# A change to a kernel

A Trainium2 kernel in Tile for eight cores. Each change is traced through the code before it is run; then its result is given, and at the end why.

## The inputs

From the reference program:

~~~python
kernel_name = 'mk_decoder_preln_d1_seqx_r4_23ee3c'
~~~

The reference program's inputs, by name, type and shape, before any split over the cores:

~~~text
x: bfloat16 [4, 512, 512]
ctx_512: bfloat16 [4, 512, 128]
L0_attn_weight_qkv: bfloat16 [3072, 512]
L0_attn_weight_proj: bfloat16 [512, 2048]
L0_ffn_gate_w: bfloat16 [8, 512]
L0_ffn_w1: bfloat16 [8, 352, 512]
L0_ffn_w2: bfloat16 [8, 352, 512]
L0_ffn_w3: bfloat16 [8, 512, 352]
L0_ffn_sw1: bfloat16 [704, 512]
L0_ffn_sw2: bfloat16 [704, 512]
L0_ffn_sw3: bfloat16 [512, 704]
~~~

## The kernel

This version passes the check below.

~~~python
from contextlib import ExitStack
from itertools import chain, islice
import numpy as np
import concourse.bass as bass
from concourse import mybir
from concourse.libnrt import PhysicalAddress, get_dma_mask_from_physical, logical_to_physical_core_id
F32 = mybir.dt.float32
BF = mybir.dt.bfloat16
I32 = mybir.dt.int32
ALU = mybir.AluOpType
ACT = mybir.ActivationFunctionType
AX = mybir.AxisListType
POOL = mybir.EngineType.Pool
GROUPS = [list(range(8))]
EPS = 1e-5
SC = 1.0 / float(np.sqrt(128.0))
XSC = 0.25
MAGIC = 0x5F1FFFF9
SEED_C, SEED_D = 0.703952253, 2.38924456
NB = 11
NS = 6
REC_LO, REC_HI = float(np.exp(-60.0)), float(np.exp(40.0))
def input_shard_spec():
    b = ("core_a", "core_b")
    return {
        "x": (b, None, None),
        "ctx_512": (b, None, None),
        "L0_attn_weight_qkv": ("hbm", None),
        "L0_attn_weight_proj": (None, "hbm"),
        "L0_ffn_w1": ("hbm", None, None),
        "L0_ffn_w2": ("hbm", None, None),
        "L0_ffn_w3": ("hbm", None, None),
    }
def phys_of_rank(arm, r):
    first = arm.logical - arm.logical % 8
    return logical_to_physical_core_id(first + r, arm.node_id_4, trn_type="TRN2")
def engines_between(a, b):
    mask = get_dma_mask_from_physical(a, b)
    return [e for e in range(16) if mask >> e & 1]
def transfer(sem, dst_phys, engines, src, dst):
    pa = PhysicalAddress.from_phys(dst_phys)
    return bass.RemoteDMATransfer(
        dma_engine_mask=sum(1 << e for e in engines),
        srcs=[src],
        dsts=[bass.Dst(dst, rid=pa.rid, pnc=pa.pnc, write_sem=sem.sem)],
        alu_op=bass.HOSTGEN_ALU_COPY,
    )
def merge(*streams, until=None):
    live = [[start, k, gen, rate] for k, (gen, start, rate) in enumerate(streams)]
    while live:
        live.sort(key=lambda e: (e[0], e[1]))
        cost = next(live[0][2], None)
        if cost is None:
            if live.pop(0)[2] is until:
                return
        else:
            live[0][0] += cost * live[0][3]
def kernel(tc, ins, outs):
    nc = tc.nc
    x_d, ctx_d = ins["x"], ins["ctx_512"]
    wqkv_d, wp_d = ins["L0_attn_weight_qkv"], ins["L0_attn_weight_proj"]
    gate_d = ins["L0_ffn_gate_w"]
    w1_d, w2_d, w3_d = ins["L0_ffn_w1"], ins["L0_ffn_w2"], ins["L0_ffn_w3"]
    sw1_d, sw2_d, sw3_d = ins["L0_ffn_sw1"], ins["L0_ffn_sw2"], ins["L0_ffn_sw3"]
    out = outs[0]
    pid = nc.partition_id()
    half = pid % 2
    comb_own = [nc.dram_tensor("comb_own%d" % i, (8, 128), BF).ap() for i in range(2)]
    comb_peer = [nc.dram_tensor("comb_peer%d" % i, (8, 128), BF).ap() for i in range(2)]
    es = ExitStack()
    with es:
        big = es.enter_context(tc.tile_pool(name="big", bufs=1))
        wk = es.enter_context(tc.tile_pool(name="wk", bufs=3))
        sml = es.enter_context(tc.tile_pool(name="sml", bufs=2))
        ps = es.enter_context(tc.psum_pool(name="ps", bufs=1))
        def sc_tile():
            return ps.tile([128, 2, 512], F32, name="sc", tag="sc", bufs=2)
        def mm(shape, dt=F32):
            return ps.tile(shape, dt, name="mm", tag="mm", bufs=3)
        def acc_tile():
            return ps.tile([128, 512], F32, name="acc", tag="acc", bufs=1)
        flip = [0]
        def evict(o, i, eng=None):
            if eng is None:
                flip[0] ^= 1
                eng = "v" if flip[0] else "s"
            if eng == "v":
                nc.vector.tensor_copy(o, i)
            else:
                nc.scalar.copy(o, i)
        xb = big.tile([128, 4, 512], BF, name="xb")
        x_v = x_d[0, :, :].rearrange("(b p) c -> p b c", p=128)
        wqT = big.tile([128, 6144], BF, name="wqT", tag="wqT")[:].rearrange("p (k r) -> p k r", k=4)
        pT = big.tile([128, 8, 512], BF, name="pT", tag="pT")
        cn = big.tile([128, 4, 128], BF, name="cn")
        gn = big.tile([8, 512], BF, name="gn")
        w1T = big.tile([128, 4, NB * 128], BF, name="w1T")
        w2T = big.tile([128, 4, NB * 128], BF, name="w2T")
        s1T = big.tile([128, 4, NS * 128], BF, name="s1T")
        s2T = big.tile([128, 4, NS * 128], BF, name="s2T")
        w3n = big.tile([128, 4, 1408], BF, name="w3n")
        s3n = big.tile([128, 4, 768], BF, name="s3n")
        s3T = big.tile([128, NS, 512], BF, name="s3T")
        nc.sync.dma_start(out=xb[:, 0, :], in_=x_v[:, 0, :])
        nc.scalar.dma_start(out=xb[:, 1, :], in_=x_v[:, 1, :])
        nc.scalar.preload_act_table_set("natural_log_exp_and_others")
        for k in range(2):
            rows = slice(k * 768, (k + 1) * 768)
            nc.sync.dma_start_transpose(out=wqT[:, :, rows], in_=wqkv_d[rows, :])
        nc.sync.dma_start(out=xb[:, 2:4, :], in_=x_v[:, 2:4, :])
        nc.sync.dma_start_transpose(out=pT[:], in_=wp_d[:, :])
        for t, d in ((s1T, sw1_d), (s2T, sw2_d)):
            nc.gpsimd.memset(t[:, :, 704:768], 0.0)
            nc.sync.dma_start_transpose(out=t[:, :, 0:704], in_=d[:, :])
        for t, d in ((w1T, w1_d), (w2T, w2_d)):
            nc.sync.dma_start_transpose(out=t[:], in_=d[:, :, :].flatten_outer_dims())
        nc.sync.dma_start(out=cn[:], in_=ctx_d[0, :, :].rearrange("(b p) c -> p b c", p=128))
        nc.sync.dma_start(out=gn[:], in_=gate_d[:, :])
        ident = big.tile([128, 128], BF, name="ident")
        nc.gpsimd.memset(ident[:], 0.0)
        nc.gpsimd.affine_select(
            out=ident[:], in_=ident[:], compare_op=ALU.not_equal, fill=1.0,
            base=0, pattern=[[-1, 128]], channel_multiplier=1,
        )
        ones = big.tile([128, 128], BF, name="ones")
        nc.vector.memset(ones[:], 1.0)
        keep = big.tile([128, 128], BF, name="keep")
        nc.gpsimd.memset(keep[:], 1.0)
        nc.gpsimd.affine_select(
            out=keep[:], in_=keep[:], compare_op=ALU.is_ge, fill=0.0,
            base=0, pattern=[[1, 128]], channel_multiplier=-1,
        )
        maskq = big.tile([128, 128], BF, name="maskq")
        nc.gpsimd.memset(maskq[:], 0.0)
        nc.gpsimd.affine_select(
            out=maskq[:], in_=maskq[:], compare_op=ALU.is_ge, fill=-1e30,
            base=0, pattern=[[-1, 128]], channel_multiplier=1,
        )
        gmask = big.tile([128, 8], F32, name="gmask")
        nc.gpsimd.memset(gmask[:], 1.0)
        nc.gpsimd.affine_select(
            out=gmask[:], in_=gmask[:], compare_op=ALU.is_ge, fill=0.0,
            base=0, pattern=[[-16, 8]], channel_multiplier=1,
        )
        nc.gpsimd.affine_select(
            out=gmask[:], in_=gmask[:], compare_op=ALU.is_ge, fill=0.0,
            base=15, pattern=[[16, 8]], channel_multiplier=-1,
        )
        epst = big.tile([128, 1], F32, name="epst")
        nc.vector.memset(epst[:], EPS)
        def ln_stats(src, tag):
            st = sml.tile([128, 6], F32, name="sta" + tag)
            mv = sml.tile([128, 1, 2], F32, name="mva" + tag)
            nc.vector.bn_stats(st[:], src)
            nc.vector.bn_aggr(mv[:, 0, :], st[:])
            return mv
        def ln_root_act(mv, tag):
            y = sml.tile([128, 1], F32, name="ya" + tag)
            nc.scalar.activation(y[:], mv[:, 0, 1:2], ACT.Ln, bias=epst[:])
            nc.scalar.activation(y[:], y[:], ACT.Exp, scale=-0.5)
            return y
        def ln_scale_act(src, tag):
            mv = ln_stats(src, tag)
            return mv, ln_root_act(mv, tag)
        def ln_scale(src, tag):
            st = sml.tile([128, 6], F32, name="st" + tag)
            mv = sml.tile([128, 1, 2], F32, name="mv" + tag)
            ve = sml.tile([128, 1], F32, name="ve" + tag)
            y = sml.tile([128, 1], F32, name="y" + tag)
            a = sml.tile([128, 1], F32, name="a" + tag)
            nv = sml.tile([128, 2], F32, name="nv" + tag)
            nc.vector.bn_stats(st[:], src)
            nc.vector.bn_aggr(mv[:, 0, :], st[:])
            v = nc.vector
            v.tensor_scalar(ve[:], mv[:, 0, 1:2], EPS, None, ALU.add)
            v.tensor_scalar(y[:].bitcast(I32), ve[:].bitcast(I32), 1, None, ALU.logical_shift_right)
            steps = ((-SEED_C, SEED_C * SEED_D), (-0.5, 1.5))
            for k, (c1, _) in enumerate(steps):
                v.tensor_scalar(nv[:, k:k + 1], mv[:, 0, 1:2], EPS, c1, ALU.add, ALU.mult)
            v.tensor_scalar(y[:].bitcast(I32), y[:].bitcast(I32), -1.0, float(MAGIC), ALU.mult, ALU.add)
            for k, (_, c0) in enumerate(steps):
                v.scalar_tensor_tensor(a[:], y[:], nv[:, k:k + 1], y[:], ALU.mult, ALU.mult)
                v.scalar_tensor_tensor(y[:], a[:], c0, y[:], ALU.add, ALU.mult)
            return mv, y
        def bad_flag(rec, n):
            ok = sml.tile([128, n], F32, name="ok%d" % n)
            cnt = sml.tile([128, 1], F32, name="cnt")
            cb16 = sml.tile([128, 1], BF, name="cb16")
            nc.vector.tensor_scalar(ok[:], rec, REC_LO, None, ALU.is_ge)
            nc.vector.scalar_tensor_tensor(ok[:], rec, REC_HI, ok[:], ALU.is_le, ALU.mult)
            nc.vector.tensor_reduce(cnt[:], ok[:], AX.X, ALU.min)
            nc.vector.tensor_copy(cb16[:], cnt[:])
            return cb16, n
        def misc(wide):
            return sc_tile()[:, 0, :] if wide else mm([128, 512])[:]
        def add_flag(cb16_n, wide=False):
            cb16, n = cb16_n
            fl = sml.tile([128, 1], I32, name="fl")
            count = misc(wide)[:, 0:1]
            nc.tensor.matmul(count, ones[:], cb16[:], start=True, stop=True)
            nc.vector.tensor_scalar(fl[:], count, 127.5, None, ALU.is_lt)
            tc.mark_branch_hint_location("redo%d" % n, "LikelyTaken")
            return fl, n
        def when_bad(fl_n):
            fl, n = fl_n
            flag = nc.values_load(fl[0:1, 0:1], min_val=0, max_val=1)
            return tc.If(flag, preferred_fallthrough_block=True, label="redo%d" % n)
        def row_softmax(s, n, scale):
            mx = wk.tile([128, 1], F32, name="mx", bufs=2)
            p = wk.tile([128, 512], BF, name="pr", bufs=1)
            nc.vector.reduce_max(mx[:], s, axis=AX.X)
            nc.vector.tensor_scalar(mx[:], mx[:], -scale, None, ALU.mult)
            nc.scalar.activation(p[:, 0:n], s, ACT.Exp, scale=scale, bias=mx[:])
            return p
        def to_keys(p, n):
            pt = mm([128, 4, 128], BF)
            o = wk.tile([128, 4, 128], BF, name="pts", bufs=1)
            for j in range(n):
                nc.tensor.transpose(pt[:, j, :], p[:, j * 128:(j + 1) * 128], ident[:])
            nc.vector.tensor_copy(o[:, 0:n, :], pt[:, 0:n, :])
            return o
        def transpose4(src, dst, eng, wide=False):
            t = misc(wide).bitcast(BF)[:, 0:512].rearrange("p (k t) -> p k t", k=4)
            for k in range(4):
                nc.tensor.transpose(t[:, k, :], src[:, k * 128:(k + 1) * 128], ident[:])
            evict(dst, t, eng)
        xn = [big.tile([128, 2, 512], BF, name="xn%d" % h, tag="xn") for h in range(2)]
        xnT = [big.tile([128, 4, 256], BF, name="xnT%d" % h) for h in range(2)]
        qT = [big.tile([128, 2, 8, 128], BF, name="qT%d" % h) for h in range(2)]
        kT = [big.tile([128, 2, 256], BF, name="kT%d" % h) for h in range(2)]
        va = [big.tile([128, 2, 2, 129], BF, name="va%d" % h) for h in range(2)]
        oT = [big.tile([128, 8, 128], BF, name="oT%d" % i, tag="oT%d" % (i % 2)) for i in range(4)]
        pb = [big.tile([128, 2, 512], BF, name="pb%d" % h) for h in range(2)]
        x2 = [big.tile([128, 512], F32, name="x2_%d" % h) for h in range(2)]
        x3 = [big.tile([128, 512], F32, name="x3_%d" % h) for h in range(2)]
        recv1 = [big.tile([128, 512], BF, name="recv1_%d" % h) for h in range(2)]
        rec = [big.tile([128, n], F32, name="rec%d" % n) for n in (16, 48, 32)]
        def norm1(h):
            stats = [ln_stats(xb[:, 2 * h + u, :], "1%d" % u) for u in range(2)]
            scales = [ln_root_act(mv, "1%d" % u) for u, mv in enumerate(stats)]
            for u in range(2):
                nc.vector.tensor_scalar(
                    xn[h][:, u, :], xb[:, 2 * h + u, :], stats[u][:, 0, 0:1], scales[u][:], ALU.subtract, ALU.mult
                )
        def norm1_T(h, eng, between=None):
            for u in range(2):
                if u and between:
                    between()
                transpose4(xn[h][:, u, :], xnT[h][:, :, u * 128:(u + 1) * 128], eng)
        wqTv = wqT.rearrange("p k (g r) -> p k g r", g=2)
        def qkv(h, engs):
            ne = [0]
            def ev(o, i):
                evict(o, i, engs[ne[0] % len(engs)])
                ne[0] += 1
            nc.gpsimd.memset(va[h][:, :, :, 128:129], 1.0)
            for g in range(2):
                t = mm([128, 2, 256])
                for k in range(4):
                    r0 = g * 768 + 512
                    nc.tensor.matmul(
                        t[:, 0, :], wqT[:, k, r0:r0 + 128], xnT[h][:, k, :], start=(k == 0), stop=(k == 3)
                    )
                ev(kT[h][:, g, :], t[:, 0, :])
                yield 0.53
                for a in range(2):
                    t = mm([128, 2, 256])
                    for u in range(2):
                        r0 = g * 768 + (2 * a + u) * 128
                        for k in range(4):
                            nc.tensor.matmul(
                                t[:, u, :], wqT[:, k, r0:r0 + 128], xnT[h][:, k, :], start=(k == 0), stop=(k == 3)
                            )
                    hd = g * 4 + 2 * a
                    ev(
                        qT[h][:, :, hd:hd + 2, :].rearrange("p b u t -> p u b t"),
                        t[:].rearrange("p u (b t) -> p u b t", b=2),
                    )
                    yield 1.05
            t = mm([128, 2, 2, 128])
            for u in range(2):
                for k in range(4):
                    nc.tensor.matmul(
                        t[:, u, :, :], xnT[h][:, k, u * 128:(u + 1) * 128], wqTv[:, k, :, 640:768],
                        start=(k == 0), stop=(k == 3),
                    )
            ev(va[h][:, :, :, 0:128], t[:])
            yield 1.05
        def attn_scores(i, g):
            p = wk.tile([128, 4, 4, 128], BF, name="p", bufs=3)
            for j0 in range(0, i + 1, 2):
                n = min(2, i + 1 - j0)
                s = sc_tile()
                for u in range(n):
                    j = j0 + u
                    nc.tensor.matmul(
                        s[:, u, :], kT[j // 2][:, g, (j % 2) * 128:(j % 2 + 1) * 128],
                        qT[i // 2][:, i % 2, 4 * g:4 * g + 4, :].rearrange("p r t -> p (r t)"),
                        start=True, stop=True,
                    )
                nc.scalar.activation(
                    p[:, j0:j0 + n, :, :].rearrange("p j r t -> p j (r t)"), s[:, 0:n, :], ACT.Exp, scale=SC
                )
            nc.vector.tensor_tensor(
                p[:, i, :, :], p[:, i, :, :], keep[:].unsqueeze(1).to_broadcast([128, 4, 128]), ALU.mult
            )
            return p
        def rec1_of(i):
            return rec[i // 2][:, (i % 2) * 8:(i % 2 + 1) * 8]
        def attn_values(i, g, p):
            on = wk.tile([128, 4, 128], BF, name="on")
            rc = rec1_of(i)
            for a in range(2):
                o = mm([128, 2, 129])
                for u in range(2):
                    for j in range(i + 1):
                        nc.tensor.matmul(
                            o[:, u, :], p[:, j, 2 * a + u, :], va[j // 2][:, j % 2, g, :],
                            start=(j == 0), stop=(j == i),
                        )
                hd = 4 * g + 2 * a
                nc.vector.reciprocal(rc[:, hd:hd + 2].unsqueeze(2), o[:, :, 128:129])
                nc.vector.tensor_tensor(
                    on[:, 2 * a:2 * a + 2, :], o[:, :, 0:128],
                    rc[:, hd:hd + 2].unsqueeze(2).to_broadcast([128, 2, 128]), ALU.mult,
                )
            return on
        def attn_out(i, g, on, eng=None):
            transpose4(on[:].rearrange("p r d -> p (r d)"), oT[i][:, 4 * g:4 * g + 4, :], eng)
        def proj(i):
            t = mm([128, 512])
            for hd in range(8):
                nc.tensor.matmul(t[:], oT[i][:, hd, :], pT[:, hd, :], start=(hd == 0), stop=(hd == 7))
            slot = half if i % 2 == 0 else 1 - half
            nc.vector.tensor_copy(pb[i // 2][:, bass.ds(slot, 1), :].rearrange("p s c -> p (s c)"), t[:])
        def attention_units(h, values_done=None):
            todo = [(2 * h + u, g) for u in range(2) for g in range(2)]
            s_q, v_q = [], []
            for n in range(len(todo) + 2):
                if n < len(todo):
                    i, g = todo[n]
                    s_q.append((i, g, attn_scores(i, g)))
                    yield 0.26 * (i + 1)
                if 1 <= n <= len(todo):
                    i, g, p = s_q[n - 1]
                    v_q.append((i, g, attn_values(i, g, p)))
                    if n == len(todo) and values_done:
                        values_done()
                    yield 0.27 * (i + 1)
                if n >= 2:
                    i, g, on = v_q[n - 2]
                    attn_out(i, g, on, "v")
                    yield 0.26
                    if g == 1:
                        proj(i)
                        yield 2.1
        def safe_attention(h):
            with tc.For_i(0, 2) as g, tc.For_i(0, 4) as r:
                hd, gg = bass.ds(g * 4 + r, 1), bass.ds(g, 1)
                for u in range(2):
                    i = 2 * h + u
                    n = (i + 1) * 128
                    s = sc_tile()
                    for j in range(i + 1):
                        nc.tensor.matmul(
                            s[:, 0, j * 128:(j + 1) * 128], qT[h][:, u, hd, :].rearrange("p h t -> p (h t)"),
                            kT[j // 2][:, gg, (j % 2) * 128:(j % 2 + 1) * 128].rearrange("p g t -> p (g t)"),
                            start=True, stop=(j < i),
                        )
                    nc.tensor.matmul(s[:, 0, i * 128:n], ident[:], maskq[:], start=False, stop=True)
                    pt = to_keys(row_softmax(s[:, 0, 0:n], n, SC), i + 1)
                    o = mm([128, 129])
                    for j in range(i + 1):
                        nc.tensor.matmul(
                            o[:], pt[:, j, :], va[j // 2][:, j % 2, gg, :].rearrange("p g d -> p (g d)"),
                            start=(j == 0), stop=(j == i),
                        )
                    r_ = wk.tile([128, 1], F32, name="r1", bufs=2)
                    on = wk.tile([128, 128], BF, name="on1", bufs=2)
                    nc.vector.reciprocal(r_[:], o[:, 128:129])
                    nc.vector.tensor_scalar(on[:], o[:, 0:128], r_[:], None, ALU.mult)
                    t = mm([128, 128], BF)
                    nc.tensor.transpose(t[:], on[:], ident[:])
                    nc.vector.tensor_copy(oT[i][:, hd, :].rearrange("p h t -> p (h t)"), t[:])
            for u in range(2):
                proj(2 * h + u)
        ctxT = big.tile([128, 512], BF, name="ctxT")
        vx = big.tile([128, 4, 8, 17], BF, name="vx")
        q2 = [big.tile([128, 4, 128], BF, name="q2_%d" % h) for h in range(2)]
        q2z = [big.tile([128, 8, 512], BF, name="q2z%d" % h, tag="q2z%d" % h) for h in range(2)]
        def context():
            t = mm([128, 512], BF)
            for tb in range(4):
                nc.tensor.transpose(t[:, tb * 128:(tb + 1) * 128], cn[:, tb, :], ident[:])
            evict(ctxT[:], t[:], "s")
            nc.gpsimd.memset(vx[:, :, :, 16:17], 1.0)
            nc.gpsimd.tensor_copy(vx[:, :, :, 0:16], cn[:].rearrange("p t (g d) -> p t g d", g=8))
        def add_own(h):
            nc.vector.tensor_tensor(
                x2[h][:], xb[:, bass.ds(2 * h + half, 1), :].rearrange("p s c -> p (s c)"), pb[h][:, 0, :], ALU.add
            )
        def norm2_rows(h):
            nc.vector.tensor_tensor(x2[h][:], x2[h][:], recv1[h][:], ALU.add)
            mv, y = ln_scale_act(x2[h][:], "2") if h == 0 else ln_scale(x2[h][:], "2")
            xn2 = wk.tile([128, 512], BF, name="xn2", bufs=1)
            nc.vector.tensor_scalar(
                xn2[:].rearrange("p (r g d) -> p g r d", r=4, g=8),
                x2[h][:].rearrange("p (g r d) -> p g r d", g=8, r=4),
                mv[:, 0, 0:1], y[:], ALU.subtract, ALU.mult,
            )
            return xn2
        def norm2_T(h, xn2):
            transpose4(xn2[:], q2[h][:], "v")
            for g in range(8):
                (nc.gpsimd if g in (5, 6, 7) else nc.vector).tensor_scalar(
                    q2z[h][:, g, :], q2[h][:].rearrange("p r t -> p (r t)"), gmask[:, g:g + 1], None, ALU.mult
                )
        def rec2_of(h):
            return rec[1][:, 16:48] if h == 0 else rec[2][:]
        def cross_units(h):
            rc = rec2_of(h).rearrange("p (g r) -> p g r", g=8)
            prev = None
            o = None
            for n in range(9):
                ps_ = []
                if n < 8:
                    for j0 in range(0, 4, 2):
                        s = sc_tile()
                        for u in range(2):
                            j = j0 + u
                            nc.tensor.matmul(
                                s[:, u, :], ctxT[:, j * 128:(j + 1) * 128], q2z[h][:, n, :], start=True, stop=True
                            )
                        px = wk.tile([128, 2, 4, 128], BF, name="px", bufs=5)
                        nc.scalar.activation(px[:].rearrange("p j r t -> p j (r t)"), s[:], ACT.Exp, scale=XSC)
                        ps_.append(px)
                        yield 0.52
                if prev is not None:
                    g = n - 1
                    if g % 4 == 0:
                        o = acc_tile()[:, 0:272].rearrange("p (g r d) -> p g r d", g=4, r=4) if h == 1 and g == 0 \
                            else mm([128, 4, 4, 17])[:]
                    for r in range(4):
                        for j in range(4):
                            nc.tensor.matmul(
                                o[:, g % 4, r, :], prev[j // 2][:, j % 2, r, :], vx[:, j, g, :],
                                start=(j == 0), stop=(j == 3),
                            )
                    if g % 4 == 3:
                        add_cross(h, g // 4, o, rc[:, g - 3:g + 1, :])
                    yield 0.45
                prev = ps_
        def add_cross(h, gq, o, rc):
            tmp = wk.tile([128, 4, 4, 16], F32, name="tmp", bufs=2)
            nc.vector.reciprocal(rc.unsqueeze(3), o[:, :, :, 16:17])
            nc.vector.tensor_tensor(
                tmp[:], o[:, :, :, 0:16], rc.unsqueeze(3).to_broadcast([128, 4, 4, 16]), ALU.mult
            )
            cols = slice(gq * 256, (gq + 1) * 256)
            nc.vector.tensor_tensor(x3[h][:, cols], x2[h][:, cols], tmp[:].rearrange("p g r d -> p (g r d)"), ALU.add)
        def safe_cross(h):
            qv = q2z[h][:].rearrange("p g (r t) -> p (g r) t", r=4)
            with tc.For_i(0, 8) as g, tc.For_i(0, 4) as r:
                s = sc_tile()
                nc.tensor.matmul(
                    s[:, 0, :], qv[:, bass.ds(g * 4 + r, 1), :].rearrange("p g t -> p (g t)"), ctxT[:],
                    start=True, stop=True,
                )
                pt = to_keys(row_softmax(s[:, 0, :], 512, XSC), 4)
                o = mm([128, 17])
                for j in range(4):
                    nc.tensor.matmul(
                        o[:], pt[:, j, :], vx[:, j, bass.ds(g, 1), :].rearrange("p g d -> p (g d)"),
                        start=(j == 0), stop=(j == 3),
                    )
                rc = wk.tile([128, 1], F32, name="r2", bufs=2)
                cols = bass.ds(g * 64 + r * 16, 16)
                nc.vector.reciprocal(rc[:], o[:, 16:17])
                nc.vector.scalar_tensor_tensor(x3[h][:, cols], o[:, 0:16], rc[:], x2[h][:, cols], ALU.mult, ALU.add)
        xT = [big.tile([128, 2, 4, 128], BF, name="xT%d" % h) for h in range(2)]
        gT = big.tile([128, 4, 8], BF, name="gT")
        cT = [big.tile([128, 128], BF, name="cT%d" % h) for h in range(2)]
        cpd = big.tile([128, 128], BF, name="cpd")
        nc.gpsimd.memset(cpd[:], 0.0)
        tv = big.tile([128, 8], F32, name="tv")
        nc.gpsimd.memset(tv[:], 3e38)
        def gate():
            t = mm([128, 4, 8], BF)
            for k in range(4):
                nc.tensor.transpose(t[:, k, :], gn[:, k * 128:(k + 1) * 128], ident[0:8, 0:8])
            evict(gT[:], t[:], "s")
        def norm3_rows(h):
            mv, y = ln_scale(x3[h][:], "3")
            xn3 = wk.tile([128, 512], BF, name="xn3", bufs=1)
            nc.vector.tensor_scalar(xn3[:], x3[h][:], mv[:, 0, 0:1], y[:], ALU.subtract, ALU.mult)
            return xn3
        def norm3_T(h, xn3, wide=True):
            transpose4(xn3[:], xT[h][:, 0, :, :], "v", wide)
        def norm3(h):
            norm3_T(h, norm3_rows(h))
        def router(h, wide=False):
            router_logits(h, wide)
            router_T(h, wide)
        def router_logits(h, wide=False):
            ls = sml.tile([128, 8], F32, name="ls")
            m8 = sml.tile([128, 8], F32, name="m8")
            mr = sml.tile([128, 8], F32, name="mr")
            ex = sml.tile([128, 8], F32, name="ex")
            sm = sml.tile([128, 1], F32, name="sm")
            lg = misc(wide)[:, 0:8]
            for k in range(4):
                nc.tensor.matmul(lg, xT[h][:, 0, k, :], gT[:, k, :], start=(k == 0), stop=(k == 3))
            nc.vector.tensor_copy(ls[:], lg)
            nc.vector.max(m8[:], ls[:])
            nc.vector.tensor_copy(tv[:, 0:2], m8[:, 0:2])
            nc.vector.match_replace(mr[:], tv[:], ls[:], 3e38)
            nc.vector.tensor_scalar(ls[:], ls[:], m8[:, 0:1], None, ALU.subtract)
            nc.scalar.activation(ex[:], ls[:], ACT.Exp)
            nc.vector.reduce_sum(sm[:], ex[:], axis=AX.X)
            nc.vector.reciprocal(sm[:], sm[:])
            nc.vector.tensor_scalar(mr[:], mr[:], 3e38, None, ALU.is_ge)
            nc.vector.scalar_tensor_tensor(cpd[:, 0:8], ex[:], sm[:], mr[:], ALU.mult, ALU.mult)
        def router_T(h, wide=False):
            t = misc(wide).bitcast(BF)[:, 0:128]
            nc.tensor.transpose(t, cpd[:], ident[:])
            evict(cT[h][:], t, "v")
        cbx = [[big.tile([128, NB, 128], BF, name="cbx%d_%d" % (h, s)) for s in range(2)] for h in range(2)]
        def spread_weights(h, slot, src):
            dst = cbx[h][slot]
            for e in range(4):
                row = src[bass.ds(half * 4 + e, 1), :]
                lo, hi = 352 * e, 352 * (e + 1)
                while lo < hi:
                    b, p = divmod(lo, 128)
                    if p == 0 and hi - lo >= 128:
                        n = (hi - lo) // 128
                        nc.sync.dma_start(out=dst[:, b:b + n, :], in_=row.unsqueeze(1).to_broadcast([128, n, 128]))
                        lo += n * 128
                    else:
                        m = min(128 - p, hi - lo)
                        nc.sync.dma_start(out=dst[p:p + m, b, :], in_=row.to_broadcast([m, 128]))
                        lo += m
        def pair_send(stream, pieces):
            dsts = [d for d, _ in pieces]
            with tc.collective(replica_groups=GROUPS, shared_outs=dsts, sems=1, stream=stream) as cc:
                for arm in tc.SwitchCoreId([POOL], n=128):
                    phys = arm.pa.phys
                    engs = engines_between(phys, phys ^ 1)
                    cut = 2 if len(pieces) > 1 else 0
                    cc.remote_dma_fused([
                        transfer(cc.sems[0], phys ^ 1, engs[cut:] if k == 0 else engs[:cut], s, d)
                        for k, (d, s) in enumerate(pieces)
                    ])
                cc.wait_inc(cc.sems[0], 16, acquire=dsts)
        def transpose_out_weights(w3T):
            for src, dst, nblk in ((s3n, s3T, NS), (w3n, w3T, NB)):
                for b in range(nblk):
                    t = mm([128, 4, 128], BF)
                    for cb in range(4):
                        nc.tensor.transpose(t[:, cb, :], src[:, cb, b * 128:(b + 1) * 128], ident[:])
                    evict(dst[:, b, :], t[:].rearrange("p k c -> p (k c)"), "v")
                    yield 0.26
        def ffn_units(xs, parts, ups_done=None):
            late = []
            def down():
                hw, n, b, w3, acc, first, last = late.pop(0)
                for u in range(n):
                    nc.tensor.matmul(
                        acc, hw[:, u, :], w3[:, b + u, :], start=(first and u == 0), stop=(last and u == n - 1)
                    )
                return 0.26 * n
            for wa, wb, w3, nblk, cb, acc, first, last in parts:
                for b in range(0, nblk, 2):
                    n = min(2, nblk - b)
                    h = mm([128, 2, 2, 128])
                    for u in range(n):
                        for v, w in ((0, wa), (1, wb)):
                            for k in range(4):
                                nc.tensor.matmul(
                                    h[:, u, v, :], w[:, k, (b + u) * 128:(b + u + 1) * 128], xs[:, k, :],
                                    start=(k == 0), stop=(k == 3),
                                )
                    th = wk.tile([128, 4, 128], F32, name="th")
                    hT = wk.tile([128, 4, 128], BF, name="hT")
                    nc.scalar.activation(th[:, 0:n, :], h[:, 0:n, 0, :], ACT.Tanh, scale=0.5)
                    nc.vector.scalar_tensor_tensor(th[:, 0:n, :], th[:, 0:n, :], 1.0, h[:, 0:n, 0, :], ALU.add, ALU.mult)
                    nc.vector.scalar_tensor_tensor(hT[:, 0:n, :], th[:, 0:n, :], 0.5, h[:, 0:n, 1, :], ALU.mult, ALU.mult)
                    hw = hT
                    if cb is not None:
                        hw = wk.tile([128, 4, 128], BF, name="hw")
                        nc.gpsimd.tensor_tensor(hw[:, 0:n, :], hT[:, 0:n, :], cb[:, b:b + n, :], ALU.mult)
                    late.append((hw, n, b, w3, acc, first and b == 0, last and b + n == nblk))
                    if last and b + n == nblk and ups_done is not None:
                        ups_done.append(True)
                    yield 0.53 * n
                    if len(late) > 2:
                        yield down()
            while late:
                yield down()
        def ffn_quads(parts, done, left):
            late = []
            def down(hw, n, b, w3, accs, c, first, last):
                w = 512 // len(accs)
                for u in range(n):
                    nc.tensor.matmul(
                        accs[c], hw[:, u, :], w3[:, b + u, c * w:(c + 1) * w],
                        start=(first and u == 0), stop=(last and u == n - 1),
                    )
            def pop():
                k, args, accs, ends = late.pop(0)
                for c in range(len(accs)):
                    down(*args, accs, c, *ends)
                if k is not None:
                    done[k]()
            for k, (xs, (b0, b1), wa, wb, w3, _, cb, accs, first, last) in enumerate(parts):
                for b in range(b0, b1, 4):
                    n = min(4, b1 - b)
                    h = sc_tile()[:].rearrange("p a (u v t) -> p (a u) v t", u=2, v=2)
                    for u in range(n):
                        for v, w in ((0, wa), (1, wb)):
                            for kk in range(4):
                                nc.tensor.matmul(
                                    h[:, u, v, :], w[:, kk, (b + u) * 128:(b + u + 1) * 128], xs[:, kk, :],
                                    start=(kk == 0), stop=(kk == 3),
                                )
                    if k == 0 and b == b0:
                        yield
                    if len(late) > 1:
                        pop()
                    th = wk.tile([128, 4, 128], F32, name="th")
                    hT = wk.tile([128, 4, 128], BF, name="hT")
                    nc.scalar.activation(th[:, 0:n, :], h[:, 0:n, 0, :], ACT.Tanh, scale=0.5)
                    nc.vector.scalar_tensor_tensor(th[:, 0:n, :], th[:, 0:n, :], 1.0, h[:, 0:n, 0, :], ALU.add, ALU.mult)
                    nc.vector.scalar_tensor_tensor(hT[:, 0:n, :], th[:, 0:n, :], 0.5, h[:, 0:n, 1, :], ALU.mult, ALU.mult)
                    hw = hT
                    if cb is not None:
                        hw = wk.tile([128, 4, 128], BF, name="hw")
                        nc.vector.tensor_tensor(hw[:, 0:n, :], hT[:, 0:n, :], cb[:, b:b + n, :], ALU.mult)
                    end = b + n == b1
                    late.append((k if end else None, (hw, n, b, w3), accs, (first and b == b0, last and end)))
            for c in range(len(late[-1][2])):
                left.append([lambda a=args, t=accs, c=c, e=ends: down(*a, t, c, *e) for _, args, accs, ends in late])
        def shared(acc, first, last):
            return (s1T, s2T, s3T, NS, None, acc, first, last)
        w3T_ = []
        def experts(h, slot, acc, first, last):
            return (w1T, w2T, w3T_[0], NB, cbx[h][slot], acc, first, last)
        def warm(n):
            t = acc_tile()
            for _ in range(n):
                nc.tensor.matmul(t[:, 0:128], ones[:], ones[:], start=True, stop=True)
        with tc.manual_schedule(engines={mybir.EngineType.DVE, mybir.EngineType.PE, mybir.EngineType.Activation}):
            warm(36)
            norm1(0)
            norm1_T(0, "v", lambda: warm(4))
            warm(6)
            q0 = qkv(0, "s")
            for _ in range(5):
                next(q0)
            norm1(1)
            merge((q0, 0, 1))
        norm1_T(1, "v")
        q1 = qkv(1, "sv")
        fl = []
        PE = {mybir.EngineType.PE}
        att0 = attention_units(0, lambda: fl.append(bad_flag(rec[0][:], 16)))
        att1 = attention_units(1, lambda: fl.append(bad_flag(rec[1][:, 0:16], 16)))
        merge((islice(att0, 12), 0, 1), (q1, 0, 1.4))
        with tc.manual_schedule(engines=PE):
            next(att1)
            next(att0)
            fl = add_flag(fl.pop())
            next(att1)
            next(att0)
        with when_bad(fl):
            safe_attention(0)
        add_own(0)
        with tc.manual_schedule(engines={POOL}):
            pair_send("e1a", [(recv1[0][:], pb[0][:, 1, :])])
            nc.gpsimd.memset(s3n[:], 0.0)
            nc.gpsimd.memset(w3n[:, :, 0:1], 0.0)
            nc.sync.dma_start(out=s3n[:, :, 0:704], in_=sw3_d[:, :].rearrange("(b p) i -> p b i", p=128))
            for cb in range(4):
                nc.sync.dma_start(
                    out=w3n[:, cb, :].rearrange("p (e i) -> p e i", e=4),
                    in_=w3_d[:, cb * 128:(cb + 1) * 128, :].rearrange("e p i -> p e i"),
                )
        def norm2(h):
            xn2 = norm2_rows(h)
            yield 0
            norm2_T(h, xn2)
            yield 0.3
        w3T = big.tile([128, 6144], BF, name="w3T", tag="wqT")[:].rearrange("p (b c) -> p b c", c=512)
        w3T_.append(w3T)
        down_T = transpose_out_weights(w3T)
        context()
        gate()
        cross0, cross1 = chain(norm2(0), cross_units(0)), cross_units(1)
        fl = []
        merge((islice(att1, 10), 0, 1), (islice(cross0, 16), 6, 1), (islice(down_T, 4), 8, 6))
        with tc.manual_schedule(engines=PE):
            fl = add_flag(fl.pop())
            for _ in att1:
                pass
        with when_bad(fl):
            safe_attention(1)
        add_own(1)
        pair_send("e1b", [(recv1[1][:], pb[1][:, 1, :])])
        merge((cross0, 0, 1), (islice(down_T, 6), 0, 4), (norm2(1), 3, 1))
        with tc.manual_schedule(engines=PE):
            fl = bad_flag(rec[1][:, 16:48], 32)
            xn3 = norm3_rows(0)
            for k in range(10):
                next(cross1)
                next(down_T, None)
                if k == 5:
                    fl = add_flag(fl)
            norm3_T(0, xn3, False)
        with when_bad(fl):
            safe_cross(0)
            norm3(0)
        recv3 = [big.tile([128, 512], BF, name="recv3_%d" % h) for h in range(2)]
        yp = [pb[h][:, 0, :] for h in range(2)]
        own0 = acc_tile()
        def step(gen, cost):
            while cost > 0:
                cost -= next(gen, 1e9)
        def stream():
            yield from ffn_units(
                xT[0][:, 0, :, :], [shared(own0[:], True, False), experts(0, 0, own0[:], False, True)]
            )
            nc.vector.tensor_tensor(x3[0][:], x3[0][:], own0[:], ALU.add)
            peer0 = acc_tile()
            yield from ffn_units(xT[0][:, 1, :, :], [experts(0, 1, peer0[:], True, True)], ups_done)
            evict(yp[0], peer0[:], "s")
        ups_done = []
        st = stream()
        with tc.manual_schedule(engines={mybir.EngineType.DVE, mybir.EngineType.PE}):
            router_logits(0)
            step(st, 1)
            step(cross1, 1.4)
            step(st, 2)
            router_T(0)
        pair_send("e2a", [(xT[0][:, 1, :, :], xT[0][:, 0, :, :]), (comb_peer[0], cT[0][0:8, :])])
        nc.sync.dma_start(out=comb_own[0], in_=cT[0][0:8, :])
        spread_weights(0, 0, comb_own[0])
        spread_weights(0, 1, comb_peer[0])
        merge((st, 0, 1), (cross1, 0, 0.7), until=cross1)
        with tc.manual_schedule(engines=PE):
            fl = bad_flag(rec[2][:], 32)
            xn3 = norm3_rows(1)
            step(st, 3)
            fl = add_flag(fl, True)
            step(st, 2.5)
            norm3_T(1, xn3)
            step(st, 0.5)
        with when_bad(fl):
            safe_cross(1)
            norm3(1)
        fin0 = big.tile([128, 512], BF, name="fin0")
        fin1 = [big.tile([128, 256], BF, name="fin1_%d" % c) for c in range(2)]
        out_v = out[:, :, :].rearrange("b (i h p) c -> i h p b c", h=2, i=2)
        def gather(name, h, pieces, engines):
            collected = [every for _, every, _ in pieces]
            with tc.collective(replica_groups=GROUPS, shared_outs=collected, sems=len(pieces), stream=name) as cc:
                for arm in tc.SwitchCoreId([POOL], n=512):
                    rank, phys = arm.logical % 8, arm.pa.phys
                    dst = phys_of_rank(arm, 0)
                    if rank == 0:
                        cc.wait_entry_barrier(synchronizes=collected)
                    for sem, (mine, every, cols) in zip(cc.sems, pieces):
                        if rank:
                            cc.remote_dma_fused([
                                transfer(sem, dst, engines_between(phys, dst)[:8], mine, every[:, rank, :])
                            ])
                        else:
                            cc.wait_inc(sem, 56, acquire=[every])
            for mine, every, cols in pieces:
                got = every.rearrange("p (b h) c -> p h b c", h=2)
                engines[0].dma_start(out=out_v[h, 0][:, 0:1, cols], in_=mine.unsqueeze(1))
                engines[0].dma_start(out=out_v[h, 1][:, :, cols], in_=got[:, 1, :, :])
                engines[1].dma_start(out=out_v[h, 0][:, 1:4, cols], in_=got[:, 0, 1:4, :])
        with tc.manual_schedule():
            step(st, 1)
            router_logits(1, True)
            while not ups_done:
                next(st)
            router_T(1, True)
            pair_send("e2b", [(xT[1][:, 1, :, :], xT[1][:, 0, :, :]), (comb_peer[1], cT[1][0:8, :])])
            nc.sync.dma_start(out=comb_own[1], in_=cT[1][0:8, :])
            spread_weights(1, 1, comb_peer[1])
            spread_weights(1, 0, comb_own[1])
            own1, peer1 = [mm([128, 256]) for _ in range(2)], mm([128, 512])
            own1, peer1 = [t[:] for t in own1], [peer1[:]]
            def send_first():
                nc.vector.tensor_tensor(fin0[:], x3[0][:], recv3[0][:], ALU.add)
                gather("g0", 0, [(fin0[:], pT[:], slice(0, 512))], [nc.sync, nc.sync])
            def send_peer():
                evict(yp[1], peer1[0], "s")
                pair_send("e3b", [(recv3[1][:], yp[1])])
            own_x, peer_x = xT[1][:, 0, :, :], xT[1][:, 1, :, :]
            left = []
            quads = ffn_quads([
                (own_x, (0, 4), *shared(own1, True, False)),
                (peer_x, (0, NB), *experts(1, 1, peer1, True, True)),
                (own_x, (0, NB), *experts(1, 0, own1, False, False)),
                (own_x, (4, NS), *shared(own1, False, True)),
            ], [send_first, send_peer, lambda: None], left)
            next(quads)
            for _ in st:
                pass
            pair_send("e3a", [(recv3[0][:], yp[0])])
            for _ in quads:
                pass
            for c in range(2):
                left[c].pop(0)()
                nc.tensor.matmul(own1[c], ident[:], recv3[1][:, c * 256:(c + 1) * 256], start=False, stop=False)
                left[c].pop(0)()
                cols = slice(c * 256, (c + 1) * 256)
                nc.vector.tensor_tensor(fin1[c][:], x3[1][:, cols], own1[c], ALU.add)
            gather("g1", 1, [
                (fin1[c][:], q2z[c][:, :, 0:256], slice(c * 256, (c + 1) * 256)) for c in range(2)
            ], [nc.sync, nc.scalar])
~~~

## The check

Each version is built for the chip and then run in the instruction-level simulator with its race detector on. The run must end, and the outputs must be finite and agree with the reference within bounds. A version can fail by a data race, a semaphore race, a deadlock, NaN or inf, wrong values, a read of memory that it has not written, or a refusal by the build. The simulator fills memory that was never written with NaN and refuses most reads of bytes that still belong to an earlier tile. Tile gives a tile its slot at its first write; tiles of one tag take their slots in the order in which the code first writes them, while other ready work may be reordered; a deadlock over slots is found when the kernel is built. The race detector takes semaphore waits and drains, with what follows from them, as order. Queue order serves between TensorE's matmuls and transposes, except in the row-tile case below; on another engine it does not order a compute instruction's write after an earlier compute instruction's read, whatever the distance. It also counts as data races, when nothing orders them, two engines on one PSUM bank and 32-partition quadrant, reads included; two matmuls from different row tiles of one tiling mode into one bank and quadrant; and two Pool instructions in which different Q7 cores both read or both write the same 16 partitions, the cores being counted from each operand's start partition. A wait on an engine's compute instruction covers its earlier compute instructions. Most reads of SBUF or PSUM bytes last written under another tensor's name are refused, padding included.

## Change 1, to the kernel above

~~~diff
--- before.py
+++ after.py
@@ -146,6 +146,8 @@
             out=gmask[:], in_=gmask[:], compare_op=ALU.is_ge, fill=0.0,
             base=15, pattern=[[16, 8]], channel_multiplier=-1,
         )
+        pmask = big.tile([128, 2], F32, name="pmask")
+        nc.vector.tensor_reduce(pmask[:], gmask[:].rearrange("p (i e) -> p e i", e=2), AX.X, ALU.add)
         epst = big.tile([128, 1], F32, name="epst")
         nc.vector.memset(epst[:], EPS)
         def ln_stats(src, tag):
@@ -387,7 +389,7 @@
         ctxT = big.tile([128, 512], BF, name="ctxT")
         vx = big.tile([128, 4, 8, 17], BF, name="vx")
         q2 = [big.tile([128, 4, 128], BF, name="q2_%d" % h) for h in range(2)]
-        q2z = [big.tile([128, 8, 512], BF, name="q2z%d" % h, tag="q2z%d" % h) for h in range(2)]
+        q2z = [big.tile([128, 2, 512], BF, name="q2z%d" % h) for h in range(2)]
         def context():
             t = mm([128, 512], BF)
             for tb in range(4):
@@ -411,61 +413,65 @@
             return xn2
         def norm2_T(h, xn2):
             transpose4(xn2[:], q2[h][:], "v")
-            for g in range(8):
-                (nc.gpsimd if g in (5, 6, 7) else nc.vector).tensor_scalar(
-                    q2z[h][:, g, :], q2[h][:].rearrange("p r t -> p (r t)"), gmask[:, g:g + 1], None, ALU.mult
+            for e in range(2):
+                nc.vector.tensor_scalar(
+                    q2z[h][:, e, :], q2[h][:].rearrange("p r t -> p (r t)"), pmask[:, e:e + 1], None, ALU.mult
                 )
         def rec2_of(h):
             return rec[1][:, 16:48] if h == 0 else rec[2][:]
         def cross_units(h):
-            rc = rec2_of(h).rearrange("p (g r) -> p g r", g=8)
+            rc = rec2_of(h).rearrange("p (i e r) -> p e i r", e=2, r=4)
             prev = None
             o = None
             for n in range(9):
-                ps_ = []
+                ps_ = None
                 if n < 8:
-                    for j0 in range(0, 4, 2):
-                        s = sc_tile()
-                        for u in range(2):
-                            j = j0 + u
+                    e, j = divmod(n, 4)
+                    s = [sc_tile() for _ in range(2)]
+                    for i in range(4):
+                        rows = slice(32 * i, 32 * i + 32)
+                        nc.tensor.matmul(
+                            s[i // 2][:, i % 2, :], ctxT[rows, j * 128:(j + 1) * 128], q2z[h][rows, e, :],
+                            start=True, stop=True,
+                        )
+                    ps_ = []
+                    for a in range(2):
+                        px = wk.tile([128, 2, 4, 128], BF, name="px", bufs=6)
+                        nc.scalar.activation(px[:].rearrange("p j r t -> p j (r t)"), s[a][:], ACT.Exp, scale=XSC)
+                        ps_.append(px)
+                    yield 0.5
+                if prev is not None:
+                    e, j = divmod(n - 1, 4)
+                    if j == 0:
+                        o = acc_tile()[:, 0:272].rearrange("p (g r d) -> p g r d", g=4, r=4) if h == 1 and e == 0 \
+                            else mm([128, 4, 4, 17])[:]
+                    for i in range(4):
+                        for r in range(4):
                             nc.tensor.matmul(
-                                s[:, u, :], ctxT[:, j * 128:(j + 1) * 128], q2z[h][:, n, :], start=True, stop=True
+                                o[:, i, r, :], prev[i // 2][:, i % 2, r, :], vx[:, j, 2 * i + e, :],
+                                start=(j == 0 and i == 0 and r == 0), stop=(j == 3), skip_group_check=True,
                             )
-                        px = wk.tile([128, 2, 4, 128], BF, name="px", bufs=5)
-                        nc.scalar.activation(px[:].rearrange("p j r t -> p j (r t)"), s[:], ACT.Exp, scale=XSC)
-                        ps_.append(px)
-                        yield 0.52
-                if prev is not None:
-                    g = n - 1
-                    if g % 4 == 0:
-                        o = acc_tile()[:, 0:272].rearrange("p (g r d) -> p g r d", g=4, r=4) if h == 1 and g == 0 \
-                            else mm([128, 4, 4, 17])[:]
-                    for r in range(4):
-                        for j in range(4):
-                            nc.tensor.matmul(
-                                o[:, g % 4, r, :], prev[j // 2][:, j % 2, r, :], vx[:, j, g, :],
-                                start=(j == 0), stop=(j == 3),
-                            )
-                    if g % 4 == 3:
-                        add_cross(h, g // 4, o, rc[:, g - 3:g + 1, :])
-                    yield 0.45
+                    if j == 3:
+                        add_cross(h, e, o, rc[:, e])
+                    yield 0.4
                 prev = ps_
-        def add_cross(h, gq, o, rc):
+        def add_cross(h, e, o, rc):
             tmp = wk.tile([128, 4, 4, 16], F32, name="tmp", bufs=2)
             nc.vector.reciprocal(rc.unsqueeze(3), o[:, :, :, 16:17])
             nc.vector.tensor_tensor(
                 tmp[:], o[:, :, :, 0:16], rc.unsqueeze(3).to_broadcast([128, 4, 4, 16]), ALU.mult
             )
-            cols = slice(gq * 256, (gq + 1) * 256)
-            nc.vector.tensor_tensor(x3[h][:, cols], x2[h][:, cols], tmp[:].rearrange("p g r d -> p (g r d)"), ALU.add)
+            to, own = (t[h][:].rearrange("p (i e c) -> p e i c", e=2, c=64)[:, e] for t in (x3, x2))
+            nc.vector.tensor_tensor(to, own, tmp[:].rearrange("p i r d -> p i (r d)"), ALU.add)
         def safe_cross(h):
-            qv = q2z[h][:].rearrange("p g (r t) -> p (g r) t", r=4)
             with tc.For_i(0, 8) as g, tc.For_i(0, 4) as r:
                 s = sc_tile()
-                nc.tensor.matmul(
-                    s[:, 0, :], qv[:, bass.ds(g * 4 + r, 1), :].rearrange("p g t -> p (g t)"), ctxT[:],
-                    start=True, stop=True,
+                qz = wk.tile([128, 128], BF, name="qz", bufs=1)
+                nc.vector.tensor_scalar(
+                    qz[:], q2[h][:, bass.ds(r, 1), :].rearrange("p r t -> p (r t)"), gmask[:, bass.ds(g, 1)],
+                    None, ALU.mult,
                 )
+                nc.tensor.matmul(s[:, 0, :], qz[:], ctxT[:], start=True, stop=True)
                 pt = to_keys(row_softmax(s[:, 0, :], 512, XSC), 4)
                 o = mm([128, 17])
                 for j in range(4):
@@ -693,11 +699,13 @@
         w3T = big.tile([128, 6144], BF, name="w3T", tag="wqT")[:].rearrange("p (b c) -> p b c", c=512)
         w3T_.append(w3T)
         down_T = transpose_out_weights(w3T)
-        context()
-        gate()
-        cross0, cross1 = chain(norm2(0), cross_units(0)), cross_units(1)
+        def prepare():
+            context()
+            gate()
+            yield 0.5
+        cross0, cross1 = chain(prepare(), norm2(0), cross_units(0)), cross_units(1)
         fl = []
-        merge((islice(att1, 10), 0, 1), (islice(cross0, 16), 6, 1), (islice(down_T, 4), 8, 6))
+        merge((islice(att1, 10), 0, 1), (islice(cross0, 12), 5, 1), (islice(down_T, 4), 8, 6))
         with tc.manual_schedule(engines=PE):
             fl = add_flag(fl.pop())
             for _ in att1:
@@ -710,10 +718,10 @@
         with tc.manual_schedule(engines=PE):
             fl = bad_flag(rec[1][:, 16:48], 32)
             xn3 = norm3_rows(0)
-            for k in range(10):
+            for k in range(7):
                 next(cross1)
                 next(down_T, None)
-                if k == 5:
+                if k == 3:
                     fl = add_flag(fl)
             norm3_T(0, xn3, False)
         with when_bad(fl):
@@ -758,6 +766,7 @@
             safe_cross(1)
             norm3(1)
         fin0 = big.tile([128, 512], BF, name="fin0")
+        gat1 = [big.tile([128, 8, 256], BF, name="gat1_%d" % c) for c in range(2)]
         fin1 = [big.tile([128, 256], BF, name="fin1_%d" % c) for c in range(2)]
         out_v = out[:, :, :].rearrange("b (i h p) c -> i h p b c", h=2, i=2)
         def gather(name, h, pieces, engines):
@@ -819,5 +828,5 @@
                 cols = slice(c * 256, (c + 1) * 256)
                 nc.vector.tensor_tensor(fin1[c][:], x3[1][:, cols], own1[c], ALU.add)
             gather("g1", 1, [
-                (fin1[c][:], q2z[c][:, :, 0:256], slice(c * 256, (c + 1) * 256)) for c in range(2)
+                (fin1[c][:], gat1[c][:], slice(c * 256, (c + 1) * 256)) for c in range(2)
             ], [nc.sync, nc.scalar])
~~~

### Trace

1. The hunks in order.
 - `pmask`, F32 [128,2], is reduced on VectorE from `gmask`.
 - `q2z[h]` shrinks from [128,8,512] to [128,2,512] and loses its explicit tag.
 - `norm2_T` makes two masked copies on VectorE; the Pool share goes.
 - `cross_units` scores with K=32 row slices into two `sc` tiles, `px` has 6 bufs, and 16 groups accumulate in one bank of `o` (`mm` or `acc`).
 - `add_cross` takes strided columns of `x3`/`x2` and a strided `rc`.
 - `safe_cross` builds `qz` from `q2` and `gmask`.
 - `context()` and `gate()` move into `prepare()`; slices and trip counts change to 12, 7 and `k == 3`.
 - `gat1[c]`, BF [128,8,256], replaces `q2z[c][:, :, 0:256]` as the g1 landing buffer.

2. Is `pmask` right? `gmask[p,g]` is 1 where `p - 16g >= 0` and `15 + 16g - p >= 0`, so g = p//16. The view `"p (i e) -> p e i"` puts g = 2i+e, and the sum over i gives 1 where (p//16)%2 == e. The input is [128,2,4], the output [128,2], both F32 in SBUF. `gmask` is complete before this in program order, and Tile orders Pool before VectorE. Closed.

3. Do the scores pick the intended group? `q2` has partition 16g+d, and so does `ctxT`. Rows 32i..32i+31 hold groups 2i and 2i+1, and `q2z[h][rows, e, :]` keeps only 2i+e. For n=0: e=0, j=0, groups 0,2,4,6. For n=5: e=1, j=1, groups 1,3,5,7. For n=7: e=1, j=3. The value product takes `vx[:, j, 2 * i + e, :]`, the same group and key block. The maths holds.

4. Do row tiles collide in a bank? `s[i // 2][:, i % 2, :]` is 512 F32 = 2 KiB, so i=0..3 go to four different banks. Start partitions 0, 32, 64 and 96 are row positions the Trainium skill lists in its tensor engine page, which also describes four K=32 tiles running together. On reuse of an `sc` slot, perhaps by another row tile after a parity shift, the new writer waits for the Exp that read the tile, and that Exp waited for the old writers. A semaphore chain orders the pair, so no race.

5. Do the 16 open groups in `o` clear each other? Start is set only for `j == 0 and i == 0 and r == 0`, an M=128 output. The Trainium skill's PSUM page says first_mm clears the whole bank on the quadrants written, and that later groups in disjoint columns overwrite where bits are clear. So i=0,r=1 at j=0 overwrites; at j=1 every group adds; at j=3 all have four terms. The 272 F32 fit one bank. These matmuls are K=128, so queue order serves. `skip_group_check=True` is an option whose definition is left out; nothing printed speaks against it.

6. Are `add_cross` shapes sound? `rc` is `"p (i e r) -> p e i r"` over 32 columns; `rc[:, e]` is [128,4,4], steps 8 and 1. The broadcast is three free dims, [4,8],[4,1],[16,0], within a 3-D pattern. Columns of `x3` become i*128 + e*64 + c, that is g*64 with g=2i+e, matching `tmp` (r d). Both e values cover 512 columns and 32 reciprocals, so `bad_flag` reads complete data once the generators finish.

7. Trip counts. `cross_units` now yields 1 + 7*2 + 1 = 16 times. `islice(cross0, 12)` takes 1 from `prepare`, 2 from `norm2`, and 9 here: n=0 (1), n=1..4 (8), ending just after `add_cross` for e=0. No `mm` accumulator is held across the If. The rest is drained by `merge((cross0, 0, 1), ...)`. `ctxT`, `vx` and `gT` are written in `prepare` before the first score.

8. Could `acc` deadlock? Seven nexts of `cross1` reach n=3 values, so `o` for e=0 still holds `acc`. `step(st, 1)` yields after one up block at 1.06, before any `down`. `step(cross1, 1.4)` then runs n=4 scores, n=4 values with `add_cross`, and n=5 scores, which releases `acc`. `step(st, 2)` runs two more up blocks; the first `down` into `own0` comes after these. The order of first writes agrees with the releases. If rounding carries the step to n=5 values, `o` holds one of three `mm` slots and two still turn over. Closed.

9. Could `px` or `sc` lock up? Each n uses two `px`; tile n reuses the slots of n-3, whose values are issued in trip n-2, before the scores of n. Both `sc` slots are freed by Exp, which needs no `mm`. No cycle.

10. `safe_cross`: `qz` is q2 row block r times group mask g, so K=128 keeps 16 rows, the same product as before. `gmask[:, bass.ds(g, 1)]` is a pointer scalar at a register offset. The Trainium skill does not say whether that is allowed; the printed code shows no refusal.

11. Space: `q2z` frees 2*(8192-2048) = 12288 bytes; `gat1` takes 8192, one more `px` 2048, `qz` 256, `pmask` a few. Net shrinkage. Closed.

12. Who writes `gat1` before its first read? The only writers are the transfers to `dst = phys_of_rank(arm, 0)`, from ranks 1 to 7 into `every[:, rank, :]`. All seven land on rank 0, which waits `cc.wait_inc(sem, 56, acquire=[every])`. There 7 pieces at 8 engines each make 56, and slots 1..7 hold data. Rank 0 reads `got[:, 1, :, :]` (slots 1,3,5,7) and `got[:, 0, 1:4, :]` (slots 2,4,6); slot 0 is not read. Rank 0 is sound.

13. Do ranks 1..7 read it as well? The loop `for mine, every, cols in pieces:` stands outside `for arm in tc.SwitchCoreId(...)`, with no rank test. So rank 1, say, also issues `engines[0].dma_start(out=out_v[h, 1][:, :, cols], in_=got[:, 1, :, :])` from its own `gat1`. No instruction on rank 1 writes that tile, and no rank sends to rank 1 in `gather`. `gat1` appears only in its allocation and in the `gather` call.

14. Does the passing code show the same hole? There `every` was `q2z[c][:, :, 0:256]`, and `norm2_T` filled all eight groups of `q2z[c]` on each core, under that name. The other gather uses `pT`, filled by `dma_start_transpose` on each core. Those reads return stale but written, finite bytes. With `gat1` the bytes on ranks 1..7 are unwritten: NaN fill, or an earlier tenant's bytes if the slot had one. Listing `gat1` in `shared_outs` moves no data to those cores. Whether the collective marks them written inside the simulator is not printed.

15. Weighing. The new attention arithmetic, banks, slot order and counts close. The finding is the output store on ranks 1..7, which reads `gat1` on every schedule with no local or remote writer. The forecast is a read of never-written memory, which could also surface as NaN on the way. The register-offset scalar in step 10 is a lesser, open risk of refusal.

Verdict before the run: it reads memory that it has not written, or goes out of bounds (chance of passing: 22 in 100).

### Result

The version read memory that it had not written, or went out of bounds.

~~~text
concourse.bass_interp.WorkerFailure: Worker process crashed during simulation: 2 (exit code 1), 3 (exit code 1), 4 (exit code 1), 5 (exit code 1), 6 (exit code 1), 7 (exit code 1), 8 (exit code 1)
Worker 2 raised RuntimeError: Attempt to read data for sbuf tensor gat1_0_2486 (id: 246) accessed memory that's uninitialized
(The other workers' errors are in this exception's `raised`, and on stderr.)
~~~

## Trying a fix

Step 13 found it: `gat1_0_2486` is `gat1[0]`, read by the stores outside the rank switch. Workers 2 to 8 are likely ranks 1 to 7, which nothing fills. Both `gat1` tiles need a local first write, ordered before the collective; the same stores on `pT` already have one.

~~~diff
--- before.py
+++ after.py
@@ -768,4 +768,6 @@
         fin0 = big.tile([128, 512], BF, name="fin0")
         gat1 = [big.tile([128, 8, 256], BF, name="gat1_%d" % c) for c in range(2)]
+        for c in range(2):
+            nc.gpsimd.memset(gat1[c][:], 0.0)
         fin1 = [big.tile([128, 256], BF, name="fin1_%d" % c) for c in range(2)]
         out_v = out[:, :, :].rearrange("b (i h p) c -> i h p b c", h=2, i=2)
~~~

Every core now writes all eight slots under the right name, so ranks 1 to 7 store finite zeros. Rank 0's memsets precede the entry barrier over `shared_outs`, as the masked copies into `q2z` did. Both tiles existed already, so space does not grow. The build and most of the simulation had got past the register-offset scalar; a race reported only later, or values never yet compared, remain the risk. Chance of passing: 86 in 100.

The patched version passed the check.

The run confirms that a local first write on each core satisfies the check; the patched version was not run on a chip. The patch quiets the check more than it mends the stores: ranks 1 to 7 still store slots that no rank sent them, now zeros, beside their own `mine`. It keeps the whole change and adds two Pool memsets, which rank 0 does not need for its data. Storing only on rank 0 would be another place.

## Why change 1 failed

The rule that decides the case follows from the check's statement: the SBUF bytes that a `dma_start` stores must be written before they are read, on each core that reads them. In the first kernel `every` was a slice of `q2z[c]`, which `norm2_T` had written on each core, and that protected the same stores. `wait_inc` writes no bytes. On a chip rank 0's gathered slots 1 to 7 would be unharmed even without a memset (not run).

The trace in hindsight. The forecast was right. Steps 12 and 13 decided it and hold, and step 14 named what protected the old landing buffer. Recounted: 7 senders at 8 engines give 56; `cross_units` yields 1 + 14 + 1 = 16; the space change is 12288 freed against 8192 + 2048 + 256 + 32 added. Step 14 left open whether listing `gat1` in `shared_outs` marks it written; the printed error, from worker 2, shows that on that core it does not. The doubts on the register-offset scalar in step 10 and `skip_group_check=True` in step 5 rested on left-out rules; the patched version keeps both lines and passes, so neither is refused by the build. The scalar stands in `safe_cross`, which runs only where `when_bad` finds its flag set; nothing printed shows that this arm ran, so the words before the second run, that the simulation had got past the scalar, claim more than the first run shows.

To carry over. When a gather's landing buffer moves from a reused tile to a fresh one, check on every core that executes the following reads, not just the receiving core, who wrote those bytes first.
